# A change to a kernel

A Trainium2 kernel in raw Bass. Each change is traced through the code before it is run; then its result is given, and at the end why.

## The inputs

The reference program's inputs, by name, type and shape:

~~~text
x: float32 [128, 128, 2048]
cond_128: float32 [128, 128]
fside_S_0: float32 [128]
L0_cond_W0: float32 [128, 128]
L0_cond_b0: float32 [128]
L0_cond_W1: float32 [128, 128]
L0_cond_b1: float32 [128]
L0_cond_W2: float32 [128, 8]
L0_cond_b2: float32 [8]
L0_cond_weight: float32 [8, 128, 128, 1]
L0_cond_bias_k: float32 [8, 128]
L1_cond_weight: float32 [128, 32, 9]
L1_cond_c_weight: float32 [128, 128]
L2_cond_W0: float32 [128, 128]
L2_cond_b0: float32 [128]
L2_cond_W1: float32 [128, 128]
L2_cond_b1: float32 [128]
L2_cond_W2: float32 [128, 8]
L2_cond_b2: float32 [8]
L2_cond_weight: float32 [8, 128, 128, 1]
L2_cond_bias_k: float32 [8, 128]
L3_cond_weight: float32 [128, 32, 9]
L3_cond_c_weight: float32 [128, 128]
~~~

## The kernel

This version passes the check below. Parts that the changes do not touch are left out, as marked.

~~~python
import concourse.bass as bass
from concourse import mybir
from contextlib import ExitStack
def build_cond_resid(nc, x, small, mix_w, mix_b, conv_w, consts, scratch, out):
    fp32 = mybir.dt.float32
    f32r = mybir.dt.float32r
    ALU = mybir.AluOpType
    ACT = mybir.ActivationFunctionType
    AX_X = mybir.AxisListType.X
    B, C, T = x.shape
    PH = 4
    G = 4
    CG = C // G
    N = T // PH
    OFF = 3
    K = mix_b.shape[0]
    NL = 4
    HALO = N + 2
    SHIFTS = OFF * PH
    HIGH, LOW = 0, 1
    MIXES, CONVS = (0, 2), (1, 3)
    FIRST = 5 * 128 + 4 + 4 * K
    COLUMN, WIDTH = (0, 1, G + 1, G + 2), (1, G, 1, G)
    ctx = ExitStack()
    with ctx:
        def sb(name, shape, dt=fp32):
            return ctx.enter_context(nc.sbuf_tensor(name, shape, dt))
        def sem(name):
            return ctx.enter_context(nc.semaphore(name))
        x_t = sb("x_t", [128, G, N])
        xp = sb("xp", [128, 2, G, N], f32r)
        y1 = sb("y1", [128, 2, PH, HALO], f32r)
        y2 = sb("y2", [128, 2, G, N], f32r)
# ... lines 34 to 37 left out
        mix_sb = {l: sb(f"mix_sb{l}", [128, C, K + 1]) for l in MIXES}
        prod = {l: sb(f"prod{l}", [128, C, K + 1]) for l in MIXES}
        m_sum = {l: sb(f"m_sum{l}", [128, C]) for l in MIXES}
        m_own = {l: sb(f"m_own{l}", [128, 2, C], f32r) for l in MIXES}
        m_parts = {l: sb(f"m_parts{l}", [128, G, 2, C], f32r) for l in MIXES}
        bias = [sb(f"bias{l}", [128, WIDTH[l]]) for l in range(NL)]
        conv_raw = {l: sb(f"conv_raw{l}", [128, SHIFTS * 128]) for l in CONVS}
        conv_parts = {l: sb(f"conv_parts{l}", [128, 2, SHIFTS, 128], f32r) for l in CONVS}
        bias_table = sb("bias_table", [128, B, sum(WIDTH)])
        att_table = sb("att_table", [128, B, len(MIXES), K + 1])
        ps = ctx.enter_context(nc.psum_tensor("ps", [128, 8, N], fp32))
        consts_sb = sb("consts_sb", [128, 160])
        ident = consts_sb[:, 0:128]
        ident_g = consts_sb[:, 128:160]
        def flat(tile, pattern):
            return tile[:].rearrange(f"lane {pattern} -> lane ({pattern})")
        room = sb("room", [128, small.shape[1]])
# ... lines 55 to 65 left out
        emb_sb = part_of([128, B])
        mlp_w_sb = part_of([128, 4, 128])
        mlp_b_sb = part_of([128, 4])
        w2_sb = part_of([128, 2, K])
        b2_sb = part_of([128, 2, K])
        assert taken[0] == FIRST
        ctx_w_sb = part_of([128, 2, G, 128])
        side_sb = part_of([128, G])
        assert taken[0] == small.shape[1]
        mix_b_sb = sb("mix_b_sb", [K, 2, 128])
        hidden0 = sb("hidden0", [128, 2, B])
        hidden1 = sb("hidden1", [128, 2, B])
        att_sb = sb("att_sb", [128, 2, K])
        att_t = sb("att_t", [K, 2, B])
# ... lines 80 to 83 left out
        first_in, ctx_in, mix_b_in = sem("first_in"), sem("ctx_in"), sem("mix_b_in")
        mix_in = {l: sem(f"mix_in{l}") for l in MIXES}
        conv_in = {l: sem(f"conv_in{l}") for l in CONVS}
        hid0_mm, ctx_mm, hid1_mm = sem("hid0_mm"), sem("ctx_mm"), sem("hid1_mm")
        logit_mm, att_mm, att_t_mm, mix_b_mm = sem("logit_mm"), sem("att_mm"), sem("att_t_mm"), sem("mix_b_mm")
        hid0_set, hid1_set, expo_set = sem("hid0_set"), sem("hid1_set"), sem("expo_set")
        conv_high_set, mix_b_read = sem("conv_high_set"), sem("mix_b_read")
        table_act, table_dve = sem("table_act"), sem("table_dve")
        dve_chain = sem("dve_chain")
        logits_set, ctx_read, att_set = sem("logits_set"), sem("ctx_read"), sem("att_set")
        att_t_set = sem("att_t_set")
        conv_ident_set, conv_set = sem("conv_ident_set"), sem("conv_set")
        scaled = {l: sem(f"scaled{l}") for l in MIXES}
        summed = {l: sem(f"summed{l}") for l in MIXES}
        own_high = {l: sem(f"own_high{l}") for l in MIXES}
        own_set = {l: sem(f"own_set{l}") for l in MIXES}
        stored = {l: sem(f"stored{l}") for l in MIXES}
        spare_set, ones_set, zeros_set = sem("spare_set"), sem("ones_set"), sem("zeros_set")
        x_in = sem("x_in")
        m_in = {l: sem(f"m_in{l}") for l in (0, 2)}
        shuffled = [sem(f"shuffled{p}") for p in range(PH)]
        out_done = sem("out_done")
        mm = [sem(f"mm{l}") for l in range(NL)]
        x_high_set, x_low_set = sem("x_high_set"), sem("x_low_set")
# ... lines 108 to 113 left out
        def steps(step):
            for i in range(-1, 3):
                step(i, False)
        def last_steps(step):
            for i in range(B - 2, B + 2):
                step(i, False)
        def has(i, inner, lag):
            return inner or 0 <= i - lag < B
        def nth(j, k):
            return 4 * j + k + 1
        def is_last(i):
            return i - 2 == B - 1
        def by_phase(q):
            return ps[:, q, :].rearrange("c (m p) -> c p m", p=PH)
        def last_out(g, p):
            return flat(x_t, "g n")[CG * g:CG * (g + 1), :].rearrange("c (n p) -> c p n", p=PH)[:, p, :]
        def segment(part, q):
            return y1[:, part, :, 1 + q * (N // PH):1 + (q + 1) * (N // PH)]
        block = ctx.enter_context(nc.Block())
        @block.sync
        def _(sp):
            def load_x(j):
                for q in range(G):
                    sp.dma_start(x_t[CG * q:CG * (q + 1)],
                                 x[j].rearrange("(g c) (q n) -> q c g n", g=G, q=G)[q]).then_inc(x_in, 16)
            def store_matrix(layer, j):
                sp.wait_ge(own_set[layer], j + 1)
                sp.dma_start(scratch[layer // 2][bass.ds(j, 1)].rearrange("s c w o -> (s c) (w o)"),
                             flat(m_own[layer], "w o").bitcast(fp32)).then_inc(stored[layer], 16)
            def load_matrix(layer, j, first):
                if not first and layer == 0:
                    sp.wait_ge(mm[layer], 4 * j)
                sp.wait_ge(stored[layer], 16 * (j + 1))
                if not first and layer == 2:
                    sp.wait_ge(mm[layer], 4 * j)
                for q in range(G):
                    sp.dma_start(m_parts[layer][CG * q:CG * (q + 1)].rearrange("c g w o -> c g (w o)").bitcast(fp32),
                                 scratch[layer // 2][bass.ds(j, 1)].rearrange("s (g c) w o -> (s c) g (w o)", g=G)).then_inc(m_in[layer], 16)
            sp.dma_start(room[:, 0:FIRST], small[:, 0:FIRST]).then_inc(first_in, 16)
            sp.dma_start(consts_sb[:], consts).then_inc(first_in, 16)
            load_x(0)
            sp.dma_start(conv_raw[1][:], conv_w[0]).then_inc(conv_in[1], 16)
            sp.dma_start(mix_sb[0][:], mix_w[0]).then_inc(mix_in[0], 16)
            sp.dma_start(mix_b_sb[:], mix_b).then_inc(mix_b_in, 16)
            sp.dma_start(room[:, FIRST:], small[:, FIRST:]).then_inc(ctx_in, 16)
            sp.dma_start(mix_sb[2][:], mix_w[1]).then_inc(mix_in[2], 16)
            sp.dma_start(conv_raw[3][:], conv_w[1]).then_inc(conv_in[3], 16)
            store_matrix(0, 0)
            def step(i, inner):
                if has(i, inner, 1) and (inner or i > 1):
                    load_matrix(2, i - 1, False)
                if has(i, inner, -1):
                    load_matrix(0, i + 1, not inner and i == -1)
                if has(i, inner, 3):
                    sp.wait_ge(in_time_set, 4 * (i - 2))
                    sp.dma_start(out[i - 3], o_t[:]).then_inc(out_done, 16)
                if not inner and i == -1:
                    sp.wait_ge(x_low_set, 4)
                    load_x(1)
                if not inner and i == 0:
                    store_matrix(2, 0)
                    load_matrix(2, 0, True)
                if has(i, inner, -2):
                    store_matrix(0, i + 2)
                if has(i, inner, 2) and (inner or not is_last(i)):
                    for g in range(G // 2):
                        sp.wait_ge(phases_set, nth(i - 2, g))
                        for p in range(PH):
                            sp.dma_start(o_ch[CG * g:CG * (g + 1), p, :], o_ph[CG * p:CG * (p + 1), g, :]).then_inc(shuffled[p], 16)
                if has(i, inner, 0) and (inner or i != 0):
                    store_matrix(2, i)
                if has(i, inner, -2) and (inner or i != -1):
                    sp.wait_ge(x_low_set, 4 * (i + 2))
                    load_x(i + 2)
                if not inner and is_last(i):
                    for g in range(G):
                        sp.wait_ge(out_act, 2 * (g + 1))
                        sp.wait_ge(out_dve, 2 * (g + 1))
                        sp.dma_start(out[i - 2][CG * g:CG * (g + 1)],
                                     flat(x_t, "g n")[CG * g:CG * (g + 1)]).then_inc(out_done, 16)
            steps(step)
            with sp.Fori(3, B - 2) as i:
                step(i, True)
            last_steps(step)
            sp.wait_ge(out_done, 16 * (B - 1 + G))
        @block.tensor
        def _(pe):
            pe.wait_ge(first_in, 32)
            for l in range(2):
                nc.tensor.matmul(ps[:, l, 0:B], mlp_w_sb[:, 2 * l, :], emb_sb, start=True, stop=True).then_inc(hid0_mm, 1)
            for l in range(2):
                pe.wait_ge(hid0_set, l + 1)
                nc.tensor.matmul(ps[:, 2 + l, 0:B], mlp_w_sb[:, 2 * l + 1, :], hidden0[:, l, :], start=True, stop=True).then_inc(hid1_mm, 1)
            for l in range(2):
                pe.wait_ge(hid1_set, l + 1)
                nc.tensor.matmul(ps[:, 4 + l, 0:K], hidden1[:, l, :], w2_sb[:, l, :], start=True, stop=True).then_inc(logit_mm, 1)
            for l in range(2):
                pe.wait_ge(att_set, l + 1)
                for k in range(K):
                    last = nc.tensor.matmul(ps[:, 6 - 2 * l + k // 4, k % 4 * B:(k % 4 + 1) * B],
                                            att_sb[:, l, k:k + 1].broadcast_to([128, 128]), ident, start=True, stop=True)
                    if k % 4 == 3:
                        last.then_inc(att_mm, 1)
            for l in range(2):
                nc.tensor.matmul(ps[0:K, l, 0:B], att_sb[:, l, :], ident, start=True, stop=True).then_inc(att_t_mm, 1)
            def keep_busy(bank, times):
                for _ in range(times):
                    nc.tensor.matmul(ps[:, bank, :], xp[:, HIGH, 0, 0:128], xp[:, HIGH, 0, :], start=True, stop=True)
            pe.wait_ge(mix_b_in, 16)
            for l in range(2):
                pe.wait_ge(att_t_set, l + 1)
                nc.tensor.matmul(ps[:, 2 + l, 0:B], mix_b_sb[:, l, :], att_t[:, l, :], start=True, stop=True).then_inc(mix_b_mm, 1)
            pe.wait_ge(ctx_in, 16)
            pe.wait_ge(table_act, 1)
            pe.wait_ge(table_dve, 1)
            for l in range(2):
                for g in range(G):
                    last = nc.tensor.matmul(ps[:, 6 + l, g * B:(g + 1) * B], ctx_w_sb[:, l, g, :], emb_sb, start=True, stop=True)
                last.then_inc(ctx_mm, 1)
            pe.wait_ge(x_high_set, 1)
            keep_busy(0, 10)
            pe.wait_ge(mix_b_read, 2)
            PASSES = ((HIGH, HIGH), (HIGH, LOW), (LOW, HIGH))
            MIX, CONV = G * len(PASSES), SHIFTS * len(PASSES)
            ROUNDS = 2 * (MIX + CONV)
            LAG = 3
            def mix(layer, j, t, k, src, wait_src, wait_bank):
                rows = slice(CG * t, CG * (t + 1))
                g, n = divmod(k, len(PASSES))
                m, a = PASSES[n]
                if t == 0 and k == 0:
                    pe.wait_ge(m_in[layer], 16 * G * (j + 1))
                if t == 0 and n == 0:
                    pe.wait_ge(wait_src, nth(j, g))
                if k == 0:
                    wait_bank(t)
                ins = nc.tensor.matmul(ps[:, t, :], m_parts[layer][rows, g, m, :], src[rows, a, g, :],
                                       start=(k == 0), stop=(k == MIX - 1))
                if k == MIX - 1:
                    ins.then_inc(mm[layer], 1)
            def conv(layer, j, t, k, src, wait_src, wait_bank):
                rows = slice(CG * t, CG * (t + 1))
                s, n = divmod(k, len(PASSES))
                p_in, q = divmod(s, OFF)
                w, a = PASSES[n]
                if t == 0 and n == 0 and q == 0:
                    wait_src(p_in)
                if k == 0:
                    wait_bank(t)
                ins = nc.tensor.matmul(ps[:, 4 + t, :], conv_parts[layer][rows, w, PH * q + p_in, :], src[rows, a, p_in, q:q + N],
                                       start=(k == 0), stop=(k == CONV - 1))
                if k == CONV - 1:
                    ins.then_inc(mm[layer], 1)
            def tile_round(i, inner, t, r):
# ... lines 268 to 271 left out
                def free3(g):
                    if last:
                        pe.wait_ge(low_set[1], nth(i - 1, g))
                    elif before:
                        pe.wait_ge(phases_set, nth(i - 3, g))
                def free2(p):
                    if now:
                        pe.wait_ge(low_set[0], nth(i, p))
                    elif last:
                        pe.wait_ge(low_set[2], nth(i - 2, p))
                def free1(g):
                    if before:
                        pe.wait_ge(phases_set, nth(i - 2, g))
                    elif last:
                        pe.wait_ge(low_set[1], nth(i - 1, g))
                def ready3(p):
                    if p == 0 and not inner and i == 2:
                        pe.wait_ge(conv_set, 2)
                    pe.wait_ge(low_set[2], nth(i - 2, p))
                def ready1(p):
                    if p == 0:
                        if not inner and i == 0:
                            pe.wait_ge(zeros_set, 1)
                            pe.wait_ge(conv_set, 1)
                            pe.wait_ge(table_act, 2)
                            pe.wait_ge(table_dve, 2)
                            pe.wait_ge(ctx_read, 2)
                        pe.wait_ge(low_set[0], nth(i, G - 1))
                if r < MIX:
                    if now:
                        mix(0, i, t, r, xp, x_low_set, free0)
                elif r < MIX + CONV:
                    if before:
                        conv(3, i - 2, t, r - MIX, y3, ready3, free3)
# ... lines 306 to 310 left out
            def step(i, inner):
                if not inner and i == 0:
                    for r in range(MIX):
                        for t in range(G):
                            tile_round(0, False, t, r)
                for r in range(ROUNDS):
                    for t in range(G):
                        own = r - LAG * t
                        if not inner and i == 0 and own < MIX:
                            continue
                        if own >= 0:
                            tile_round(i, inner, t, own)
                        elif inner or i >= 0:
                            tile_round(i - 1, inner, t, own + ROUNDS)
# ... lines 325 to 329 left out
        def _(act):
# ... lines 331 to 333 left out
            for l in range(2):
                act.wait_ge(hid0_mm, l + 1)
                nc.scalar.activation(hidden0[:, l, :], ps[:, l, 0:B], ACT.Gelu, bias=mlp_b_sb[:, 2 * l:2 * l + 1]).then_inc(hid0_set, 1)
            for l in range(2):
                act.wait_ge(hid1_mm, l + 1)
                nc.scalar.activation(hidden1[:, l, :], ps[:, 2 + l, 0:B], ACT.Gelu,
                                     bias=mlp_b_sb[:, 2 * l + 1:2 * l + 2]).then_inc(hid1_set, 1)
            for l in range(2):
                act.wait_ge(logits_set, l + 1)
                nc.scalar.activation(expo[:, l, :], logits[:, l, :], ACT.Exp, bias=neg_max[:, l:l + 1],
                                     accum_out=total[:, l:l + 1]).then_inc(expo_set, 1)
            def conv_high_part(layer):
                act.wait_ge(conv_ident_set, layer // 2 + 1)
                nc.scalar.copy(flat(conv_parts[layer], "w s m")[:, 0:SHIFTS * 128], conv_raw[layer][:]).then_inc(conv_high_set, 1)
            def att_rows(l):
                act.wait_ge(att_mm, 2 * l + 1)
                nc.scalar.copy(att_table[:, :, l, 0:4].rearrange("c j k -> c k j"),
                               ps[:, 6 - 2 * l, :].rearrange("c (k j) -> c k j", k=4)).then_inc(table_act, 1)
            def x_high(j, first):
                act.wait_ge(x_in, 16 * G * (j + 1))
                if not first:
                    act.wait_ge(mm[0], 4 * j)
                for g in range(G):
                    nc.scalar.copy(xp[:, HIGH, g, :], x_t[:, g, :]).then_inc(x_high_set, 1)
            att_rows(0)
            x_high(0, True)
            conv_high_part(1)
            att_rows(1)
            for l in range(2):
                act.wait_ge(mix_b_mm, l + 1)
                nc.scalar.copy(bias_table[:, :, COLUMN[2 * l]], ps[:, 2 + l, 0:B]).then_inc(mix_b_read, 1)
            for l in range(2):
                act.wait_ge(ctx_mm, l + 1)
                for g in range(G):
                    last = nc.scalar.activation(bias_table[:, :, COLUMN[2 * l + 1] + g], ps[:, 6 + l, g * B:(g + 1) * B],
                                                ACT.Identity, bias=side_sb[:, g:g + 1])
                last.then_inc(ctx_read, 1)
            def high(layer, j, k, dst, src, first):
                act.wait_ge(mm[layer], nth(j, k))
                if k == 0:
                    act.wait_ge(bias_set[layer], j + 1)
                    if not first:
                        act.wait_ge(mm[layer + 1], 4 * j)
                nc.scalar.activation(dst, src, ACT.Identity,
                                     bias=bias[layer][:, k % WIDTH[layer]:k % WIDTH[layer] + 1]).then_inc(high_set[layer], 1)
            def step(i, inner):
                now, last, before = has(i, inner, 0), has(i, inner, 1), has(i, inner, 2)
                if last:
                    for g in range(G):
                        high(1, i - 1, g, y2[:, HIGH, g, :], ps[:, 4 + g, :], not inner and i == 1)
                if now:
                    for q in range(G):
                        high(0, i, q, segment(HIGH, q), by_phase(q), not inner and i == 0)
                if now and has(i, inner, -1):
                    x_high(i + 1, False)
                if before:
                    final = not inner and is_last(i)
                    for g in range(G):
                        act.wait_ge(mm[3], nth(i - 2, g))
                        if g == 0:
                            act.wait_ge(bias_set[3], i - 1)
                            if final:
                                act.wait_ge(x_low_set, 4 * B)
                            elif inner or i > 2:
                                for p in range(PH):
                                    act.wait_ge(shuffled[p], 16 * G * (i - 2))
                        if final:
                            for p in range(2):
                                rows = slice(CG * p, CG * (p + 1))
                                nc.scalar.activation(last_out(g, p), ps[rows, 4 + g, :], ACT.Identity,
                                                     bias=bias[3][rows, g:g + 1]).then_inc(out_act, 1)
                        else:
                            nc.scalar.activation(o_ph[:, g, :], ps[:, 4 + g, :], ACT.Identity,
                                                 bias=bias[3][:, g:g + 1]).then_inc(phases_set, 1)
                if not inner and i == 0:
                    conv_high_part(3)
                if last:
                    for p in range(PH):
                        high(2, i - 1, p, y3[:, HIGH, p, 1:N + 1], ps[:, p, :], not inner and i == 1)
                if before and (inner or not is_last(i)):
                    act.wait_ge(phases_set, 4 * (i - 1))
                    if inner or i > 2:
                        act.wait_ge(in_time_set, 4 * (i - 2))
                    for g in range(G // 2, G):
                        for p in range(PH):
                            act.dma_start(o_ch[CG * g:CG * (g + 1), p, :], o_ph[CG * p:CG * (p + 1), g, :]).then_inc(shuffled[p], 16)
            steps(step)
            with act.Fori(3, B - 2) as i:
# ... lines 422 to 424 left out
        def _(dve):
            chained = [0]
            def chain(ins):
                chained[0] += 1
                ins.then_inc(dve_chain, 1)
                dve.wait_ge(dve_chain, chained[0])
            def conv_identity(layer):
                dve.wait_ge(conv_in[layer], 16)
                shifts = conv_raw[layer][:].rearrange("p (s m) -> p s m", s=SHIFTS)
                for p in range(PH):
                    own = shifts[:, PH + p, CG * p:CG * (p + 1)]
                    last = nc.vector.tensor_tensor(own, own, ident_g, ALU.add)
                last.then_inc(conv_ident_set, 1)
            def conv_low_part(layer):
                dve.wait_ge(conv_high_set, layer // 2 + 1)
                parts = flat(conv_parts[layer], "w s m")
                nc.vector.tensor_tensor(parts[:, SHIFTS * 128:], conv_raw[layer][:], parts[:, 0:SHIFTS * 128].bitcast(fp32),
                                        ALU.subtract).then_inc(conv_set, 1)
            def att_rows(l):
                dve.wait_ge(att_mm, 2 * l + 2)
                nc.vector.tensor_copy(att_table[:, :, l, 4:K].rearrange("c j k -> c k j"),
                                      ps[:, 7 - 2 * l, :].rearrange("c (k j) -> c k j", k=4)).then_inc(table_dve, 1)
            def matrix(layer, j, first):
                l = layer // 2
                if first:
                    dve.wait_ge(mix_in[layer], 16)
                    dve.wait_ge(ones_set, 1)
                    dve.wait_ge(table_act, l + 1)
                    dve.wait_ge(table_dve, l + 1)
                if not first:
                    dve.wait_ge(summed[layer], j)
                nc.vector.tensor_tensor(prod[layer][:], mix_sb[layer][:],
                                        att_table[:, bass.ds(j, 1), l, :].broadcast_to([128, C, K + 1]),
                                        ALU.mult).then_inc(scaled[layer], 1)
                dve.wait_ge(scaled[layer], j + 1)
                nc.vector.tensor_reduce(m_sum[layer][:], prod[layer][:], AX_X, ALU.add).then_inc(summed[layer], 1)
                dve.wait_ge(summed[layer], j + 1)
                if not first:
                    dve.wait_ge(stored[layer], 16 * j)
                nc.vector.tensor_copy(m_own[layer][:, HIGH], m_sum[layer][:]).then_inc(own_high[layer], 1)
                dve.wait_ge(own_high[layer], j + 1)
                nc.vector.tensor_tensor(m_own[layer][:, LOW], m_sum[layer][:], m_own[layer][:, HIGH].bitcast(fp32),
                                        ALU.subtract).then_inc(own_set[layer], 1)
            dve.wait_ge(first_in, 32)
            for l in range(2):
                dve.wait_ge(logit_mm, l + 1)
                chain(nc.vector.tensor_tensor(logits[:, l, :], ps[:, 4 + l, 0:K], b2_sb[:, l, :], ALU.add))
                chain(nc.vector.reduce_max(top[:, l:l + 1], logits[:, l, :], AX_X))
                nc.vector.tensor_scalar(neg_max[:, l:l + 1], top[:, l:l + 1], -1.0, None, ALU.mult).then_inc(logits_set, 1)
            for l in range(2):
                dve.wait_ge(expo_set, l + 1)
                chain(nc.vector.reciprocal(inv[:, l:l + 1], total[:, l:l + 1]))
                nc.vector.tensor_scalar(att_sb[:, l, :], expo[:, l, :], inv[:, l:l + 1], None, ALU.mult).then_inc(att_set, 1)
            att_rows(0)
            matrix(0, 0, True)
            for l in range(2):
                dve.wait_ge(att_t_mm, l + 1)
                nc.vector.tensor_copy(att_t[:, l, :], ps[0:K, l, 0:B]).then_inc(att_t_set, 1)
            conv_identity(1)
            att_rows(1)
            matrix(0, 1, False)
            conv_low_part(1)
            def low(layer, j, k, dst, src, high):
                dve.wait_ge(high_set[layer], nth(j, k))
                nc.vector.scalar_tensor_tensor(out=dst, in0=src, scalar=bias[layer][:, k % WIDTH[layer]:k % WIDTH[layer] + 1],
                                               in1=high.bitcast(fp32), op0=ALU.add, op1=ALU.subtract).then_inc(low_set[layer], 1)
            def step(i, inner):
                now, last = has(i, inner, 0), has(i, inner, 1)
                if last:
                    for g in range(G):
                        low(1, i - 1, g, y2[:, LOW, g, :], ps[:, 4 + g, :], y2[:, HIGH, g, :])
                if now:
                    for q in range(G):
                        low(0, i, q, segment(LOW, q), by_phase(q), segment(HIGH, q))
                if not inner and i == 0:
                    matrix(2, 0, True)
                if now and has(i, inner, -2):
                    matrix(0, i + 2, False)
                if now and (inner or i != 0):
                    matrix(2, i, False)
                if not inner and is_last(i):
                    dve.wait_ge(bias_set[3], B)
                    dve.wait_ge(x_low_set, 4 * B)
                    for g in range(G):
                        dve.wait_ge(mm[3], nth(i - 2, g))
                        for p in range(2, PH):
                            rows = slice(CG * p, CG * (p + 1))
                            nc.vector.tensor_scalar(last_out(g, p), ps[rows, 4 + g, :], bias[3][rows, g:g + 1], None,
                                                    ALU.add).then_inc(out_dve, 1)
                if last:
                    for p in range(PH):
                        low(2, i - 1, p, y3[:, LOW, p, 1:N + 1], ps[:, p, :], y3[:, HIGH, p, 1:N + 1])
# ... lines 517 to 520 left out
        @block.gpsimd
        def _(pool):
            nc.gpsimd.memset(spare[:], 0.0).then_inc(spare_set, 1)
            nc.gpsimd.memset(att_table[:, :, :, K:K + 1], 1.0).then_inc(ones_set, 1)
            for beside in (y1, y3):
                last = nc.gpsimd.memset(beside[:, :, :, 0:HALO:HALO - 1].bitcast(fp32), 0.0)
            last.then_inc(zeros_set, 1)
            def conv_identity(layer):
                pool.wait_ge(conv_in[layer], 16)
                shifts = conv_raw[layer][:].rearrange("p (s m) -> p s m", s=SHIFTS)
                for p in range(PH):
                    own = shifts[:, PH + p, CG * p:CG * (p + 1)]
                    last = nc.gpsimd.tensor_tensor(own, own, ident_g, ALU.add)
                last.then_inc(conv_ident_set, 1)
            def conv_low_part(layer):
                pool.wait_ge(conv_high_set, layer // 2 + 1)
                parts = flat(conv_parts[layer], "w s m")
                nc.gpsimd.tensor_tensor(parts[:, SHIFTS * 128:], conv_raw[layer][:], parts[:, 0:SHIFTS * 128].bitcast(fp32),
                                        ALU.subtract).then_inc(conv_set, 1)
            def set_bias(layer, j):
                nc.gpsimd.tensor_copy(bias[layer][:], bias_table[:, bass.ds(j, 1), COLUMN[layer]:COLUMN[layer] + WIDTH[layer]].rearrange("c j g -> c (j g)")).then_inc(bias_set[layer], 1)
            def x_low(j):
                for g in range(G):
                    pool.wait_ge(x_high_set, nth(j, g))
                    nc.gpsimd.tensor_tensor(xp[:, LOW, g, :], x_t[:, g, :], xp[:, HIGH, g, :].bitcast(fp32),
                                            ALU.subtract).then_inc(x_low_set, 1)
            def in_time(j):
                ov = o_t[:].rearrange("c (n p) -> c p n", p=PH)
                for p in range(PH):
                    nc.gpsimd.tensor_copy(ov[:, p, :], o_ch[:, p, :]).then_inc(in_time_set, 1)
            def step(i, inner):
                now, last, before = has(i, inner, 0), has(i, inner, 1), has(i, inner, 2)
                if now and last:
                    pool.wait_ge(low_set[1], 4 * i)
                    set_bias(1, i)
                if now and (inner or i + 1 < B):
                    pool.wait_ge(low_set[0], 4 * (i + 1))
                    set_bias(0, i + 1)
                if now and has(i, inner, -1):
                    x_low(i + 1)
                if not inner and i == 0:
                    conv_low_part(3)
                if before and (inner or i - 1 < B):
                    pool.wait_ge(phases_set, 4 * (i - 1))
                    set_bias(3, i - 1)
                if before and (inner or not is_last(i)):
                    if inner or i > 2:
                        pool.wait_ge(out_done, 16 * (i - 2))
                    for p in range(PH):
                        pool.wait_ge(shuffled[p], 16 * G * (i - 1))
                if last and (inner or i < B):
                    pool.wait_ge(low_set[2], 4 * i)
                    set_bias(2, i)
                if before and (inner or not is_last(i)):
                    in_time(i - 2)
            pool.wait_ge(first_in, 32)
            x_low(0)
            pool.wait_ge(mix_b_read, 2)
            pool.wait_ge(ctx_read, 2)
            for layer in range(NL):
                set_bias(layer, 0)
            conv_identity(3)
            steps(step)
            with pool.Fori(3, B - 2) as i:
                step(i, True)
            last_steps(step)
def kernel(x, cond_128, fside_S_0, **weights):
# ... lines 588 to 593 left out
    B, C, T = x.shape
    K = w["L0_cond_bias_k"].shape[0]
    G, PH, SHIFTS = 4, 4, 12
    CG = C // G
    TAPS = w["L1_cond_weight"].shape[2]
# ... lines 599 to 633 left out
    aps = {name: nc.dram_tensor(name, a.shape, mybir.dt.from_np(a.dtype), kind="ExternalInput").ap()
           for name, a in arrays.items()}
    scratch = nc.dram_tensor("mixed", (2, B, C, 2, C), mybir.dt.float32, kind="Internal").ap()
    out = nc.dram_tensor("out", (B, C, T), mybir.dt.float32, kind="ExternalOutput").ap()
# ... lines 638 to 641 left out
~~~

## The check

Each version is built for the chip and then run in the instruction-level simulator with its race detector on. The run must end, and the outputs must be finite and agree with the reference within bounds. A version can fail by a data race, a semaphore race, a deadlock, NaN or inf, wrong values, a read of memory that it has not written, or a refusal by the build. The simulator fills memory that was never written with NaN and refuses most reads of bytes that still belong to an earlier tile.

## Change 1, to the kernel above

~~~diff
--- before.py
+++ after.py
@@ -45,6 +45,8 @@
         conv_parts = {l: sb(f"conv_parts{l}", [128, 2, SHIFTS, 128], f32r) for l in CONVS}
         bias_table = sb("bias_table", [128, B, sum(WIDTH)])
         att_table = sb("att_table", [128, B, len(MIXES), K + 1])
+        att_first = sb("att_first", [128, len(MIXES), K + 1])
+        spread = sb("spread", [128, 128], f32r)
         ps = ctx.enter_context(nc.psum_tensor("ps", [128, 8, N], fp32))
         consts_sb = sb("consts_sb", [128, 160])
         ident = consts_sb[:, 0:128]
@@ -98,6 +100,10 @@
         own_high = {l: sem(f"own_high{l}") for l in MIXES}
         own_set = {l: sem(f"own_set{l}") for l in MIXES}
         stored = {l: sem(f"stored{l}") for l in MIXES}
+        att_first_mm, att_first_set = sem("att_first_mm"), sem("att_first_set")
+        spread_set, spread_mm = sem("spread_set"), sem("spread_mm")
+        spread_act, spread_dve = sem("spread_act"), sem("spread_dve")
+        filler_set = sem("filler_set")
         spare_set, ones_set, zeros_set = sem("spare_set"), sem("ones_set"), sem("zeros_set")
         x_in = sem("x_in")
         m_in = {l: sem(f"m_in{l}") for l in (0, 2)}
@@ -141,29 +147,32 @@
                 sp.dma_start(scratch[layer // 2][bass.ds(j, 1)].rearrange("s c w o -> (s c) (w o)"),
                              flat(m_own[layer], "w o").bitcast(fp32)).then_inc(stored[layer], 16)
             def load_matrix(layer, j, first):
-                if not first and layer == 0:
+                if layer == 0:
+                    sp.wait_ge(stored[layer], 16 * j)
                     sp.wait_ge(mm[layer], 4 * j)
-                sp.wait_ge(stored[layer], 16 * (j + 1))
-                if not first and layer == 2:
-                    sp.wait_ge(mm[layer], 4 * j)
+                else:
+                    sp.wait_ge(stored[layer], 16 * (j + 1))
+                    if not first:
+                        sp.wait_ge(mm[layer], 4 * j)
                 for q in range(G):
                     sp.dma_start(m_parts[layer][CG * q:CG * (q + 1)].rearrange("c g w o -> c g (w o)").bitcast(fp32),
                                  scratch[layer // 2][bass.ds(j, 1)].rearrange("s (g c) w o -> (s c) g (w o)", g=G)).then_inc(m_in[layer], 16)
             sp.dma_start(room[:, 0:FIRST], small[:, 0:FIRST]).then_inc(first_in, 16)
             sp.dma_start(consts_sb[:], consts).then_inc(first_in, 16)
+            sp.dma_start(mix_b_sb[:], mix_b).then_inc(mix_b_in, 16)
+            sp.dma_start(mix_sb[0][:], mix_w[0]).then_inc(mix_in[0], 16)
             load_x(0)
             sp.dma_start(conv_raw[1][:], conv_w[0]).then_inc(conv_in[1], 16)
-            sp.dma_start(mix_sb[0][:], mix_w[0]).then_inc(mix_in[0], 16)
-            sp.dma_start(mix_b_sb[:], mix_b).then_inc(mix_b_in, 16)
             sp.dma_start(room[:, FIRST:], small[:, FIRST:]).then_inc(ctx_in, 16)
             sp.dma_start(mix_sb[2][:], mix_w[1]).then_inc(mix_in[2], 16)
             sp.dma_start(conv_raw[3][:], conv_w[1]).then_inc(conv_in[3], 16)
-            store_matrix(0, 0)
             def step(i, inner):
                 if has(i, inner, 1) and (inner or i > 1):
                     load_matrix(2, i - 1, False)
-                if has(i, inner, -1):
-                    load_matrix(0, i + 1, not inner and i == -1)
+                if not inner and i in (0, 1):
+                    store_matrix(0, i + 1)
+                if has(i, inner, 0) and has(i, inner, -1):
+                    load_matrix(0, i + 1, False)
                 if has(i, inner, 3):
                     sp.wait_ge(in_time_set, 4 * (i - 2))
                     sp.dma_start(out[i - 3], o_t[:]).then_inc(out_done, 16)
@@ -173,7 +182,7 @@
                 if not inner and i == 0:
                     store_matrix(2, 0)
                     load_matrix(2, 0, True)
-                if has(i, inner, -2):
+                if has(i, inner, -2) and (inner or i > 0):
                     store_matrix(0, i + 2)
                 if has(i, inner, 2) and (inner or not is_last(i)):
                     for g in range(G // 2):
@@ -198,51 +207,72 @@
             sp.wait_ge(out_done, 16 * (B - 1 + G))
         @block.tensor
         def _(pe):
-            pe.wait_ge(first_in, 32)
-            for l in range(2):
-                nc.tensor.matmul(ps[:, l, 0:B], mlp_w_sb[:, 2 * l, :], emb_sb, start=True, stop=True).then_inc(hid0_mm, 1)
-            for l in range(2):
-                pe.wait_ge(hid0_set, l + 1)
-                nc.tensor.matmul(ps[:, 2 + l, 0:B], mlp_w_sb[:, 2 * l + 1, :], hidden0[:, l, :], start=True, stop=True).then_inc(hid1_mm, 1)
-            for l in range(2):
-                pe.wait_ge(hid1_set, l + 1)
-                nc.tensor.matmul(ps[:, 4 + l, 0:K], hidden1[:, l, :], w2_sb[:, l, :], start=True, stop=True).then_inc(logit_mm, 1)
-            for l in range(2):
-                pe.wait_ge(att_set, l + 1)
+            def keep_busy(times):
+                for _ in range(times):
+                    nc.tensor.matmul(ps[:, 7, :], y2[:, HIGH, 0, 0:128], y2[:, HIGH, 0, :], start=True, stop=True)
+            def att_to_all(l):
                 for k in range(K):
                     last = nc.tensor.matmul(ps[:, 6 - 2 * l + k // 4, k % 4 * B:(k % 4 + 1) * B],
                                             att_sb[:, l, k:k + 1].broadcast_to([128, 128]), ident, start=True, stop=True)
                     if k % 4 == 3:
                         last.then_inc(att_mm, 1)
+            pe.wait_ge(filler_set, 1)
+            keep_busy(7)
+            pe.wait_ge(first_in, 32)
+            for l in range(2):
+                nc.tensor.matmul(ps[:, l, 0:B], mlp_w_sb[:, 2 * l, :], emb_sb, start=True, stop=True).then_inc(hid0_mm, 1)
+            keep_busy(1)
+            for l in range(2):
+                pe.wait_ge(hid0_set, l + 1)
+                nc.tensor.matmul(ps[:, 2 + l, 0:B], mlp_w_sb[:, 2 * l + 1, :], hidden0[:, l, :], start=True, stop=True).then_inc(hid1_mm, 1)
+            keep_busy(1)
+            for l in range(2):
+                pe.wait_ge(hid1_set, l + 1)
+                nc.tensor.matmul(ps[:, 4 + l, 0:K], hidden1[:, l, :], w2_sb[:, l, :], start=True, stop=True).then_inc(logit_mm, 1)
+            keep_busy(3)
+            for l in range(2):
+                pe.wait_ge(att_set, l + 1)
+                nc.tensor.matmul(ps[:, 2 + l, 0:K], ident[:, 0:1].broadcast_to([128, 128]), att_sb[:, l, :],
+                                 start=True, stop=True).then_inc(att_first_mm, 1)
             for l in range(2):
                 nc.tensor.matmul(ps[0:K, l, 0:B], att_sb[:, l, :], ident, start=True, stop=True).then_inc(att_t_mm, 1)
-            def keep_busy(bank, times):
-                for _ in range(times):
-                    nc.tensor.matmul(ps[:, bank, :], xp[:, HIGH, 0, 0:128], xp[:, HIGH, 0, :], start=True, stop=True)
+            att_to_all(0)
             pe.wait_ge(mix_b_in, 16)
             for l in range(2):
                 pe.wait_ge(att_t_set, l + 1)
-                nc.tensor.matmul(ps[:, 2 + l, 0:B], mix_b_sb[:, l, :], att_t[:, l, :], start=True, stop=True).then_inc(mix_b_mm, 1)
-            pe.wait_ge(ctx_in, 16)
-            pe.wait_ge(table_act, 1)
-            pe.wait_ge(table_dve, 1)
-            for l in range(2):
-                for g in range(G):
-                    last = nc.tensor.matmul(ps[:, 6 + l, g * B:(g + 1) * B], ctx_w_sb[:, l, g, :], emb_sb, start=True, stop=True)
-                last.then_inc(ctx_mm, 1)
-            pe.wait_ge(x_high_set, 1)
-            keep_busy(0, 10)
+                nc.tensor.matmul(ps[:, 2 + l, B:2 * B], mix_b_sb[:, l, :], att_t[:, l, :], start=True, stop=True).then_inc(mix_b_mm, 1)
+            att_to_all(1)
+            pe.wait_ge(spread_set, 1)
+            pe.wait_ge(own_set[0], 1)
+            for g in range(G):
+                rows = slice(CG * g, CG * (g + 1))
+                nc.tensor.matmul(ps[:, g, N // 2:], spread[rows, :], flat(m_own[0], "w o")[rows, :],
+                                 start=True, stop=True).then_inc(spread_mm, 1)
+            def side_bias():
+                pe.wait_ge(ctx_in, 16)
+                pe.wait_ge(table_act, 1)
+                pe.wait_ge(table_dve, 1)
+                for l in range(2):
+                    for g in range(G):
+                        last = nc.tensor.matmul(ps[:, 6 + l, g * B:(g + 1) * B], ctx_w_sb[:, l, g, :], emb_sb, start=True, stop=True)
+                    last.then_inc(ctx_mm, 1)
             pe.wait_ge(mix_b_read, 2)
             PASSES = ((HIGH, HIGH), (HIGH, LOW), (LOW, HIGH))
             MIX, CONV = G * len(PASSES), SHIFTS * len(PASSES)
             ROUNDS = 2 * (MIX + CONV)
             LAG = 3
-            def mix(layer, j, t, k, src, wait_src, wait_bank):
+            def mix(layer, j, t, k, src, wait_src, wait_bank, first=False):
                 rows = slice(CG * t, CG * (t + 1))
                 g, n = divmod(k, len(PASSES))
                 m, a = PASSES[n]
                 if t == 0 and k == 0:
-                    pe.wait_ge(m_in[layer], 16 * G * (j + 1))
+                    if layer == 2:
+                        pe.wait_ge(m_in[layer], 16 * G * (j + 1))
+                    elif first:
+                        pe.wait_ge(spread_act, 1)
+                        pe.wait_ge(spread_dve, 1)
+                    else:
+                        pe.wait_ge(m_in[layer], 16 * G * j)
                 if t == 0 and n == 0:
                     pe.wait_ge(wait_src, nth(j, g))
                 if k == 0:
@@ -284,6 +314,10 @@
                         pe.wait_ge(phases_set, nth(i - 2, g))
                     elif last:
                         pe.wait_ge(low_set[1], nth(i - 1, g))
+                    elif g < 2:
+                        pe.wait_ge(table_act, 2 + g)
+                    else:
+                        pe.wait_ge(ctx_read, g - 1)
                 def ready3(p):
                     if p == 0 and not inner and i == 2:
                         pe.wait_ge(conv_set, 2)
@@ -293,13 +327,10 @@
                         if not inner and i == 0:
                             pe.wait_ge(zeros_set, 1)
                             pe.wait_ge(conv_set, 1)
-                            pe.wait_ge(table_act, 2)
-                            pe.wait_ge(table_dve, 2)
-                            pe.wait_ge(ctx_read, 2)
                         pe.wait_ge(low_set[0], nth(i, G - 1))
                 if r < MIX:
                     if now:
-                        mix(0, i, t, r, xp, x_low_set, free0)
+                        mix(0, i, t, r, xp, x_low_set, free0, not inner and i == 0)
                 elif r < MIX + CONV:
                     if before:
                         conv(3, i - 2, t, r - MIX, y3, ready3, free3)
@@ -313,6 +344,7 @@
                     for r in range(MIX):
                         for t in range(G):
                             tile_round(0, False, t, r)
+                    side_bias()
                 for r in range(ROUNDS):
                     for t in range(G):
                         own = r - LAG * t
@@ -345,29 +377,35 @@
             def conv_high_part(layer):
                 act.wait_ge(conv_ident_set, layer // 2 + 1)
                 nc.scalar.copy(flat(conv_parts[layer], "w s m")[:, 0:SHIFTS * 128], conv_raw[layer][:]).then_inc(conv_high_set, 1)
-            def att_rows(l):
-                act.wait_ge(att_mm, 2 * l + 1)
-                nc.scalar.copy(att_table[:, :, l, 0:4].rearrange("c j k -> c k j"),
-                               ps[:, 6 - 2 * l, :].rearrange("c (k j) -> c k j", k=4)).then_inc(table_act, 1)
+            def att_rows(bank, l, half):
+                act.wait_ge(att_mm, 2 * l + half + 1)
+                nc.scalar.copy(att_table[:, :, l, 4 * half:4 * half + 4].rearrange("c j k -> c k j"),
+                               ps[:, bank, :].rearrange("c (k j) -> c k j", k=4)).then_inc(table_act, 1)
             def x_high(j, first):
                 act.wait_ge(x_in, 16 * G * (j + 1))
                 if not first:
                     act.wait_ge(mm[0], 4 * j)
                 for g in range(G):
                     nc.scalar.copy(xp[:, HIGH, g, :], x_t[:, g, :]).then_inc(x_high_set, 1)
-            att_rows(0)
+            def side_bias():
+                for l in range(2):
+                    act.wait_ge(ctx_mm, l + 1)
+                    for g in range(G):
+                        last = nc.scalar.activation(bias_table[:, :, COLUMN[2 * l + 1] + g], ps[:, 6 + l, g * B:(g + 1) * B],
+                                                    ACT.Identity, bias=side_sb[:, g:g + 1])
+                    last.then_inc(ctx_read, 1)
+            for l in range(2):
+                act.wait_ge(att_t_mm, l + 1)
+                nc.scalar.copy(att_t[:, l, :], ps[0:K, l, 0:B]).then_inc(att_t_set, 1)
+            att_rows(6, 0, 0)
+            for l in range(2):
+                act.wait_ge(mix_b_mm, l + 1)
+                nc.scalar.copy(bias_table[:, :, COLUMN[2 * l]], ps[:, 2 + l, B:2 * B]).then_inc(mix_b_read, 1)
             x_high(0, True)
+            act.wait_ge(spread_mm, 2)
+            nc.scalar.copy(m_parts[0][:, 0:2].rearrange("c g w o -> c g (w o)"), ps[:, 0:2, N // 2:]).then_inc(spread_act, 1)
             conv_high_part(1)
-            att_rows(1)
-            for l in range(2):
-                act.wait_ge(mix_b_mm, l + 1)
-                nc.scalar.copy(bias_table[:, :, COLUMN[2 * l]], ps[:, 2 + l, 0:B]).then_inc(mix_b_read, 1)
-            for l in range(2):
-                act.wait_ge(ctx_mm, l + 1)
-                for g in range(G):
-                    last = nc.scalar.activation(bias_table[:, :, COLUMN[2 * l + 1] + g], ps[:, 6 + l, g * B:(g + 1) * B],
-                                                ACT.Identity, bias=side_sb[:, g:g + 1])
-                last.then_inc(ctx_read, 1)
+            att_rows(4, 1, 0)
             def high(layer, j, k, dst, src, first):
                 act.wait_ge(mm[layer], nth(j, k))
                 if k == 0:
@@ -384,6 +422,9 @@
                 if now:
                     for q in range(G):
                         high(0, i, q, segment(HIGH, q), by_phase(q), not inner and i == 0)
+                if not inner and i == 0:
+                    att_rows(5, 1, 1)
+                    side_bias()
                 if now and has(i, inner, -1):
                     x_high(i + 1, False)
                 if before:
@@ -428,44 +469,47 @@
                 chained[0] += 1
                 ins.then_inc(dve_chain, 1)
                 dve.wait_ge(dve_chain, chained[0])
-            def conv_identity(layer):
-                dve.wait_ge(conv_in[layer], 16)
-                shifts = conv_raw[layer][:].rearrange("p (s m) -> p s m", s=SHIFTS)
-                for p in range(PH):
-                    own = shifts[:, PH + p, CG * p:CG * (p + 1)]
-                    last = nc.vector.tensor_tensor(own, own, ident_g, ALU.add)
-                last.then_inc(conv_ident_set, 1)
             def conv_low_part(layer):
                 dve.wait_ge(conv_high_set, layer // 2 + 1)
                 parts = flat(conv_parts[layer], "w s m")
                 nc.vector.tensor_tensor(parts[:, SHIFTS * 128:], conv_raw[layer][:], parts[:, 0:SHIFTS * 128].bitcast(fp32),
                                         ALU.subtract).then_inc(conv_set, 1)
-            def att_rows(l):
-                dve.wait_ge(att_mm, 2 * l + 2)
-                nc.vector.tensor_copy(att_table[:, :, l, 4:K].rearrange("c j k -> c k j"),
-                                      ps[:, 7 - 2 * l, :].rearrange("c (k j) -> c k j", k=4)).then_inc(table_dve, 1)
-            def matrix(layer, j, first):
+            def att_rows(bank, l, half):
+                dve.wait_ge(att_mm, 2 * l + half + 1)
+                nc.vector.tensor_copy(att_table[:, :, l, 4 * half:4 * half + 4].rearrange("c j k -> c k j"),
+                                      ps[:, bank, :].rearrange("c (k j) -> c k j", k=4)).then_inc(table_dve, 1)
+            def att_of_first(l):
+                dve.wait_ge(att_first_mm, l + 1)
+                nc.vector.tensor_copy(att_first[:, l, 0:K], ps[:, 2 + l, 0:K]).then_inc(att_first_set, 1)
+            def matrix(layer, j, first=False, second=False):
                 l = layer // 2
                 if first:
                     dve.wait_ge(mix_in[layer], 16)
                     dve.wait_ge(ones_set, 1)
-                    dve.wait_ge(table_act, l + 1)
-                    dve.wait_ge(table_dve, l + 1)
-                if not first:
+                    dve.wait_ge(att_first_set, l + 1)
+                    att = att_first[:, l:l + 1, :]
+                else:
                     dve.wait_ge(summed[layer], j)
-                nc.vector.tensor_tensor(prod[layer][:], mix_sb[layer][:],
-                                        att_table[:, bass.ds(j, 1), l, :].broadcast_to([128, C, K + 1]),
+                    att = att_table[:, bass.ds(j, 1), l, :]
+                nc.vector.tensor_tensor(prod[layer][:], mix_sb[layer][:], att.broadcast_to([128, C, K + 1]),
                                         ALU.mult).then_inc(scaled[layer], 1)
                 dve.wait_ge(scaled[layer], j + 1)
                 nc.vector.tensor_reduce(m_sum[layer][:], prod[layer][:], AX_X, ALU.add).then_inc(summed[layer], 1)
                 dve.wait_ge(summed[layer], j + 1)
-                if not first:
+                if layer == 0 and second:
+                    dve.wait_ge(spread_mm, G)
+                elif layer == 0 and not first:
+                    dve.wait_ge(stored[layer], 16 * (j - 1))
+                elif not first:
                     dve.wait_ge(stored[layer], 16 * j)
                 nc.vector.tensor_copy(m_own[layer][:, HIGH], m_sum[layer][:]).then_inc(own_high[layer], 1)
                 dve.wait_ge(own_high[layer], j + 1)
                 nc.vector.tensor_tensor(m_own[layer][:, LOW], m_sum[layer][:], m_own[layer][:, HIGH].bitcast(fp32),
                                         ALU.subtract).then_inc(own_set[layer], 1)
+            nc.vector.memset(y2[:, HIGH, 0, :].bitcast(fp32), 0.0).then_inc(filler_set, 1)
             dve.wait_ge(first_in, 32)
+            nc.vector.tensor_copy(spread[:].rearrange("c (t o) -> c t o", t=G),
+                                  ident_g.rearrange("c (t o) -> c t o", t=1).broadcast_to([128, G, CG])).then_inc(spread_set, 1)
             for l in range(2):
                 dve.wait_ge(logit_mm, l + 1)
                 chain(nc.vector.tensor_tensor(logits[:, l, :], ps[:, 4 + l, 0:K], b2_sb[:, l, :], ALU.add))
@@ -475,14 +519,17 @@
                 dve.wait_ge(expo_set, l + 1)
                 chain(nc.vector.reciprocal(inv[:, l:l + 1], total[:, l:l + 1]))
                 nc.vector.tensor_scalar(att_sb[:, l, :], expo[:, l, :], inv[:, l:l + 1], None, ALU.mult).then_inc(att_set, 1)
-            att_rows(0)
-            matrix(0, 0, True)
-            for l in range(2):
-                dve.wait_ge(att_t_mm, l + 1)
-                nc.vector.tensor_copy(att_t[:, l, :], ps[0:K, l, 0:B]).then_inc(att_t_set, 1)
-            conv_identity(1)
-            att_rows(1)
-            matrix(0, 1, False)
+            for l in range(2):
+                att_of_first(l)
+            matrix(0, 0, first=True)
+            for g in range(G):
+                if g == 1:
+                    dve.wait_ge(spread_mm, G)
+                    nc.vector.tensor_copy(m_parts[0][:, 2:4].rearrange("c g w o -> c g (w o)"), ps[:, 2:4, N // 2:]).then_inc(spread_dve, 1)
+                dve.wait_ge(x_high_set, g + 1)
+                nc.vector.tensor_tensor(xp[:, LOW, g, :], x_t[:, g, :], xp[:, HIGH, g, :].bitcast(fp32),
+                                        ALU.subtract).then_inc(x_low_set, 1)
+            att_rows(7, 0, 1)
             conv_low_part(1)
             def low(layer, j, k, dst, src, high):
                 dve.wait_ge(high_set[layer], nth(j, k))
@@ -497,11 +544,17 @@
                     for q in range(G):
                         low(0, i, q, segment(LOW, q), by_phase(q), segment(HIGH, q))
                 if not inner and i == 0:
-                    matrix(2, 0, True)
-                if now and has(i, inner, -2):
-                    matrix(0, i + 2, False)
+                    dve.wait_ge(table_act, 1)
+                    dve.wait_ge(table_dve, 1)
+                    matrix(0, 1, second=True)
+                    matrix(2, 0, first=True)
+                if not inner and i == 1:
+                    matrix(0, 2)
+                    dve.wait_ge(table_act, 3)
+                if now and has(i, inner, -2) and (inner or i != 0):
+                    matrix(0, i + 2)
                 if now and (inner or i != 0):
-                    matrix(2, i, False)
+                    matrix(2, i)
                 if not inner and is_last(i):
                     dve.wait_ge(bias_set[3], B)
                     dve.wait_ge(x_low_set, 4 * B)
@@ -521,6 +574,7 @@
         @block.gpsimd
         def _(pool):
             nc.gpsimd.memset(spare[:], 0.0).then_inc(spare_set, 1)
+            nc.gpsimd.memset(att_first[:, :, K:K + 1], 1.0)
             nc.gpsimd.memset(att_table[:, :, :, K:K + 1], 1.0).then_inc(ones_set, 1)
             for beside in (y1, y3):
                 last = nc.gpsimd.memset(beside[:, :, :, 0:HALO:HALO - 1].bitcast(fp32), 0.0)
@@ -574,12 +628,14 @@
                 if before and (inner or not is_last(i)):
                     in_time(i - 2)
             pool.wait_ge(first_in, 32)
-            x_low(0)
+            conv_identity(1)
             pool.wait_ge(mix_b_read, 2)
-            pool.wait_ge(ctx_read, 2)
-            for layer in range(NL):
+            for layer in MIXES:
                 set_bias(layer, 0)
             conv_identity(3)
+            pool.wait_ge(ctx_read, 2)
+            for layer in CONVS:
+                set_bias(layer, 0)
             steps(step)
             with pool.Fori(3, B - 2) as i:
                 step(i, True)
~~~

### Trace

1. Hunks in order.
   - Buffers: `att_first` [128,2,K+1], `spread` [128,128] f32r.
   - Semaphores: seven added.
   - SP: `load_matrix(0, ...)` counts `stored[0]` one lower. The first store and load of layer 0 go, `store_matrix(0, i + 1)` comes at i=0,1, and the input loads are reordered.
   - PE: bank 7 filler reading `y2`; a matmul for the attention of batch 0 in banks 2 and 3; `mix_b` moved to columns B:2B; `spread` matmuls into columns N//2: of banks 0-3; `side_bias` after the first mix.
   - PE waits: `mix`, `free1`, `ready1`.
   - ACT: `att_t` copies, `att_rows` by bank, a copy of half of `m_parts[0]`, `side_bias` in step 0.
   - DVE: `matrix` variants, `x_low` of batch 0, the other half of `m_parts[0]`.
   - Pool: `conv_identity(1)`, a later `ctx_read` wait, `att_first` memset.

2. Shapes. `ps[:, bank, :]` splits as (k j) with k=4 and j=B, so N = 4B. With 128 partitions of attention rows, B = 128 and N = 512. One `ps` bank is 2 KiB, and C = 128, CG = 32. `flat(m_own[0])` is 256 wide, matching `N // 2:`. SBUF growth is 72 + 512 bytes, which is small.

3. Does `spread` reproduce the scratch round trip? The copy gives `spread[c, 32t+o] = ident_g[c, o]`. From the name and its use in `conv_identity`, `ident_g` is an identity repeated every 32 rows; its filling is not printed. The matmul over rows 32g..32g+31 then puts m_own[32g+o] at partition 32t+o of bank g. The removed load put `scratch` row (g c) at partition 32q+c, group g, which is the same layout. Operands are f32r on both sides and start at partitions 0, 32, 64, 96.

4. Who writes `m_parts[0]` before mix(0,0)? ACT writes groups 0:2 after `spread_mm` 2, and DVE writes 2:4 after `spread_mm` G. PE waits `spread_act` 1 and `spread_dve` 1 at t=0, k=0. Tiles t>0 follow on the same queue. Both copies are also finished before the mix overwrites banks 0-3.

5. Layer 0 counters by hand.
   - SP i=0: store 1 (`own_set` 2) makes `stored` 16. `load_matrix(0,1)` waits 16 and `mm[0]` 4, then gives `m_in` 64. `mix(0,1)` waits 16·4·1 = 64.
   - SP i=1: store 2 gives 32, load 2 waits 32 and `mm[0]` 8, and store 3 follows.
   - SP i=2: load 3 waits 48, then store 4.
   - Only one store is in flight when its count is waited on.
   - DVE: matrix(0,1) waits `spread_mm` 4, as PE is the reader of `m_own`. matrix(0,2) waits 16, matrix(0,3) waits 32, and a middle trip j waits 16(j-1), the end of store j-1.
   - Last: i=B-3 makes matrix B-1, and i=B-2 loads it.
   These agree.

6. Does the start deadlock?
   - PE needs `att_t_set` (ACT, first after the softmax), then `own_set[0]` 1 (DVE, after `att_of_first`), then `mix_b_read` 2 (ACT).
   - ACT then does `x_high(0)`, waits `spread_mm` 2 and does `conv_high_part(1)`, whose `conv_ident_set` 1 comes from Pool right after `first_in`.
   - DVE's `x_low` and `conv_low_part(1)` follow.
   - PE mixes, then `side_bias` waits `table_act` 1 and `table_dve` 1, both already issued.
   - ACT step 0 needs `bias_set[0]` 1. Pool does `set_bias` for MIXES before its `ctx_read` 2 wait, so that closes.
   - conv 1 on bank 5 waits `table_act` 3, from ACT after high(0,0).
   - Pool resumes after ACT's `side_bias`.
   No cycle appears.

7. Attention tables. Layer 0 halves: bank 6 by ACT (`att_mm` 1), bank 7 by DVE (`att_mm` 2). DVE waits both counts before `matrix(0, 1, second=True)`. Layer 1: bank 4 (`att_mm` 3) gives `table_act` 2 and bank 5 (`att_mm` 4) gives 3. DVE waits `table_act` 3 before matrix(2,1). matrix(2,0) reads `att_first`, whose ones column is written by Pool ahead of `ones_set`; both memsets use the same partitions, so each core meets them in its own order.

8. Two engines now increment `x_low_set`. Can Pool's come early? Pool's x_low(1) needs `x_high_set` 5, and ACT's x_high(1) waits `mm[0]` 4, which follows PE's wait on `x_low_set` 4. The groups are separated. `load_x(1)` waits `x_low_set` 4, after DVE's last read of `x_t`.
   `conv_set` likewise has DVE first: Pool waits `low_set[0]` 4, issued on DVE after `conv_low_part(1)`, before `conv_low_part(3)`.

9. Filler. DVE zeroes `y2[:, HIGH, 0, :]`, PE waits `filler_set`, and ACT's later write to `y2` waits `mm[1]`, behind the filler on PE. Bank 7 is read by nobody until `att_to_all(0)`. All 512 columns that the filler reads have been written.

10. PSUM banks 2 and 3 need more care. DVE reads `ps[:, 2 + l, 0:K]` after `att_first_mm`, and PE writes `ps[:, 2 + l, B:2 * B]` after `att_t_set`, an ACT signal. Does PE wait `att_first_set`? It does not before that matmul. The columns 0:8 and 128:256 are disjoint, so no bytes are shared, but the bank and quadrants are. The Trainium skill's PSUM page says two engines in one bank and quadrant at the same time raise `PSUM_COLLISION` even at different addresses.

11. The same pattern recurs. `spread` for g=2,3 writes columns 256:512 while ACT may be reading 128:256, since `mix_b_read` 2 is waited only afterwards. DVE's copy from banks 2:4 is likewise unordered against those ACT reads.
   How close are they in time? Between `att_first_mm` and the `mix_b` matmul stand two `att_t` matmuls and eight fp32 matmuls of `att_to_all(0)`, against DVE copies of 8 columns. Between `mix_b_mm` and `spread` stand eight more, plus the wait for DVE's 1152-element multiply and reduce. Simultaneous access is unlikely here, though no semaphore forbids it.

12. Other banks. Bank 0/1: ACT's `att_t` reads precede `att_t_set`, which PE waits on before `spread`. Banks 4-7: `free1` waits `table_act` 2, `table_act` 3, `ctx_read` 1 and `ctx_read` 2, one for each bank. Part of `tile_round` and all of `free0` are left out.

13. Weighing. Values, counts and byte-level order all close. The riskiest new access is PE's write to banks 2 and 3 beside DVE's read. Its bytes are kept apart by `B:2 * B` against `0:K`, and its time by the matmuls in between, not by a wait. A detector that demands order for each bank would report a PSUM conflict there first; one that follows bytes or real overlap would not. The forecast leans to a pass, with a data race as the alternative.

Verdict before the run: it passes the check (chance of passing: 61 in 100).

### Result

The version failed with a data race.

~~~text
PsumBankConflict: PSUM bank conflict (core 0): PE WRITE(ps) and the earlier DVE READ(ps) both use PSUM bank 2, partitions 0-31, and nothing orders them: the earlier instruction is DVE instruction #13 and engine PE is only synchronized with DVE instructions through #12.
Prior Instruction I-3384 : DVE TensorCopy wait:S[att_first_mm]>=1 out=[dt.float32@att_first_set:[[18, 128], [1, 8]]] in=[dt.float32@ps_set+1024:[[4096, 128], [1, 8]]]  update:S[att_first_set]++1
Current Instruction I-366 :  PE Matmult wait:S[att_t_set]>=1 out=[dt.float32@ps_set+1152:[[4096, 128], [1, 128]]] in=[dt.float32@att_t_set:[[256, 8], [1, 128]], dt.float32@mix_b_sb_set:[[256, 8], [1, 128]]] start_tensor_calc=True stop_tensor_calc=True tile_size=(32, 128) tile_position=(0, 0)  update:S[mix_b_mm]++1
Prior Instruction Traceback:
  File 
~~~

## Trying a fix

Step 10 found this pair: DVE instruction #13, waiting `att_first_mm` 1, reads bank 2 at +1024, and I-366 writes it at +1152 behind `att_t_set` 1 only. PE needs `att_first_set`. Step 11's twin, `spread` against ACT's reads, needs `mix_b_read` 2 earlier.

~~~diff
--- before.py
+++ after.py
@@ -240,4 +240,5 @@
             pe.wait_ge(mix_b_in, 16)
             for l in range(2):
+                pe.wait_ge(att_first_set, l + 1)
                 pe.wait_ge(att_t_set, l + 1)
                 nc.tensor.matmul(ps[:, 2 + l, B:2 * B], mix_b_sb[:, l, :], att_t[:, l, :], start=True, stop=True).then_inc(mix_b_mm, 1)
@@ -245,4 +246,5 @@
             pe.wait_ge(spread_set, 1)
             pe.wait_ge(own_set[0], 1)
+            pe.wait_ge(mix_b_read, 2)
             for g in range(G):
                 rows = slice(CG * g, CG * (g + 1))
@@ -257,5 +259,4 @@
                         last = nc.tensor.matmul(ps[:, 6 + l, g * B:(g + 1) * B], ctx_w_sb[:, l, g, :], emb_sb, start=True, stop=True)
                     last.then_inc(ctx_mm, 1)
-            pe.wait_ge(mix_b_read, 2)
             PASSES = ((HIGH, HIGH), (HIGH, LOW), (LOW, HIGH))
             MIX, CONV = G * len(PASSES), SHIFTS * len(PASSES)
~~~

Both DVE reads now precede the `mix_b` matmuls, and both ACT reads precede `spread`, which also orders DVE's later copy of banks 2 and 3. Neither wait closes a cycle: `att_of_first` needs only `att_first_mm`, and ACT's `mix_b` reads come before its `spread_mm` wait. No count or space changes. Banks 4 to 7 are covered by the table and `ctx_read` waits. A fault hidden behind the first, perhaps in left-out lines, is the remaining risk. Chance of passing: 86 in 100.

The patched version passed the check.

The passing run confirms that both waits fit together without a deadlock; the moved `mix_b_read` wait was not tested alone, and the patched version was not run on a chip. The patch cures the fault. It also makes `spread` for g=0 and 1 wait, which these pairs do not need: by reading, a wait at g == 2 would cover banks 2 and 3, but that is not run. "behind `att_t_set` 1 only" is false: PE had also waited `att_set` 2. "Both DVE reads now precede the `mix_b` matmuls" holds only bank by bank: the wait for count 1 lets the first matmul run before DVE's read of bank 3, which it does not touch.

## Why change 1 failed

The rule goes by bank and quadrant, not by bytes: the Trainium skill's PSUM page states it, and the message applies it. In the earlier kernel DVE had no such read of bank 2, and DVE itself raised `att_t_set`. Now ACT raises it, after a wait on `att_t_mm`, which PE issues. ACT's earlier waits on `logits_set` cover only DVE instructions before the read, so that chain carries nothing of DVE's read.

On a chip the page makes simultaneous access a `PSUM_COLLISION`. PE issues one attention matmul, two `att_t` matmuls and eight more in between, so whether the accesses would overlap there is not run and unclear.

The trace in hindsight. Step 10 found the exact pair and its missing wait. Steps 11 and 13 then discounted it: "Simultaneous access is unlikely here, though no semaphore forbids it". They left open that the detector might judge by bytes or by real overlap. The check as printed says that the race detector is on and that a data race fails a version; the message's "nothing orders them" shows that time between instructions does not count as order. Counting DVE instructions to `att_set` 2 (one memset, one `spread` copy, six for the logits, four for the softmax) would have shown the next one uncovered.

Step 11 is also false where it says that DVE's copy from banks 2:4 is "likewise unordered" against ACT's reads. DVE waits `x_high_set` 1 at g == 0, before that copy, and ACT raises it in `x_high(0, True)`, behind its `mix_b` reads. Step 11's count is slightly short for the first read: the second `att_first_mm` matmul also stands in between.

The second pair in step 11, `spread` against ACT's reads of columns 128:256, is ordered in the patched version. Whether that pair would have been reported without the moved wait is not run.

To carry over. When a change packs a new result into unused columns of a PSUM bank, or moves a copy to another engine, find a chain of semaphores and program order from every earlier access by another engine to that bank and quadrant to the new access. Disjoint columns and intervening work are not such a chain.
